# A change to a kernel

A Trainium2 kernel in raw Bass. Each change is traced through the code before it is run; then its result is given, and at the end why.

## The inputs

From the reference program:

~~~python
kernel_name = 'mk_adaln_ffn_d1_seqx_r2_156cc9'
~~~

The reference program's inputs, by name, type and shape:

~~~text
x: float32 [8, 512, 1024]
cond_1: float32 [8, 1]
L0_cond_Wq: float32 [1024, 1024]
L0_cond_Wk: float32 [1024, 1024]
L0_cond_Wv: float32 [1024, 1024]
L0_cond_Wo: float32 [1024, 1024]
L0_ffn_weight: float32 [1024, 1024]
L0_ffn_bias: float32 [1024]
~~~

## The kernel

This version passes the check below. Parts that the changes do not touch are left out, as marked.

~~~python
import concourse.bass as bass
from concourse import mybir
from contextlib import ExitStack
F32 = mybir.dt.float32
F32R = mybir.dt.float32r
BF16 = mybir.dt.bfloat16
ALU = mybir.AluOpType
ACT = mybir.ActivationFunctionType
AX = mybir.AxisListType
P = 128
B, S, D = 8, 512, 1024
DH = 64
KT = D // P
HG = 4
NG = D // DH // HG
EG = HG * DH
# ... lines 17 to 22 left out
MAGIC = 12582912.0
TILES = B * S // P
def due(value):
    return not isinstance(value, int) or value > 0
def apart(eng, passed):
    eng.sem_inc(passed, 1)
def adaln_ffn_kernel(nc, x, xT, cond, wq, wk, wv, wo, wf, bias, out):
# ... lines 30 to 32 left out
    with ExitStack() as ctx:
        def sb(name, shape, dt, scope=ctx):
            return scope.enter_context(nc.sbuf_tensor(name, shape, dt))
        def sem(name):
            return ctx.enter_context(nc.semaphore(name))
# ... lines 38 to 42 left out
        alpha = sb("alpha", [P, 3], F32)
# ... lines 44 to 50 left out
        HALF = D // 2
        CH = KT // 2
# ... lines 53 to 56 left out
        v_tmp = sb("v_tmp", [P, 4, HALF], F32, v_ctx)
        wv_last = sb("wv_last", [P, 3, 2, CH * HALF], F32R, v_ctx)
        xv = sb("xv", [P, 7, 2, CH * P], F32R, v_ctx)
        v_out = sb("v_out", [P, 2, D // DH // 2, 2, DH], F32R, v_ctx)
        v_ctx.close()
        WP = KT * EG
# ... lines 63 to 67 left out
        w_raw_all = sb("w_raw", [P, 2 * WP], F32)
        w_raw = [w_raw_all[:, i * WP:(i + 1) * WP].rearrange("p (k e) -> p k e", e=EG) for i in range(2)]
# ... lines 70 to 98 left out
        proj_ps = [ctx.enter_context(nc.psum_tensor(f"proj_ps{i}", [P, S], F32)) for i in range(2)]
        s_ps = [ctx.enter_context(nc.psum_tensor(f"s_ps{i}", [P, S], F32)) for i in range(2)]
        wf_totals = s_ps[0][:, S - KT:S]
        t_ps = [ctx.enter_context(nc.psum_tensor(f"t_ps{i}", [P, S], F32)) for i in range(2)]
        o_ps = [ctx.enter_context(nc.psum_tensor(f"o_ps{i}", [P, S], F32)) for i in range(2)]
# ... lines 104 to 110 stand in the diff
        x_in = [sem(f"x_in{i}") for i in range(4)]
        x_hi_done = sem("x_hi_done")
        x_lo_done = [sem(f"x_lo_done{i}") for i in range(2)]
# ... lines 114 to 116 left out
        proj_lo_done = sem("proj_lo_done")
# ... lines 118 to 125 left out
        pt_hi_done = sem("pt_hi_done")
        pt_lo_done = sem("pt_lo_done")
        pv_done = sem("pv_done")
# ... lines 129 to 142 stand in the diff
                pe.wait_ge(wqk_lo_done, g * 4 + gi + 1)
            if gi == 0:
                pe.wait_ge(x_lo_done[k % 2], it * (KT // 2) + k // 2 + 1)
            col = slice(n * P, (n + 1) * P)
# ... lines 147 to 149 left out
            for i, (l, r) in enumerate(passes):
                mm = pe.matmul(out, l, r, start=(k == 0 and i == 0), stop=(k == KT - 1 and i == 2))
            if gi == NPROJ - 1:
                mm.then_inc(x_free, 1)
            elif k == KT - 1:
                mm.then_inc(proj_done, 1)
        def proj_ready(eng, it, gi):
            if gi == NPROJ - 1:
                eng.wait_ge(x_free, it * KT + KT)
            else:
                if due(count := it * (NPROJ - 1) + gi + 1):
                    eng.wait_ge(proj_done, count)
        def halves(gi):
            _, blk = groups[gi]
            return [(2 * blk, slice(0, DH), slice(DH, P)), (2 * blk + 1, slice(DH, P), slice(0, DH))]
        def evac_hi(act, it, gi):
            kind, n = groups[gi]
            bank = proj_ps[gi % 2]
            proj_ready(act, it, gi)
            if due(count := (it - 1) * UNITS + (n + 1) * 2 * QT):
                act.wait_ge(s_done, count)
            if kind == "q":
                act.wait_ge(scale_ready, it + 1)
            for head, src, _ in halves(gi):
                if kind == "q":
                    act.activation(q_st[src, head, :], bank[src, :], ACT.Copy,
                                   scale=q_scale[src, 0:1]).then_inc(proj_hi_done, 1)
                else:
                    if head % 2 == 0:
                        if due(count := it * 32):
                            act.wait_ge(k_swapped[n], count)
                    act.activation(k_st[src, head, :], bank[src, :], ACT.Copy).then_inc(proj_hi_done, 1)
        def evac_lo(dve, it, gi):
            kind, n = groups[gi]
            bank = proj_ps[gi % 2]
            for i, (head, src, dst) in enumerate(halves(gi)):
                if due(count := it * NEV + EVAC[gi] - 1 + i):
                    dve.wait_ge(proj_hi_done, count)
                if kind == "q":
                    dve.scalar_tensor_tensor(out=q_st[dst, head, :], in0=bank[src, :], scalar=q_scale[src, 0:1],
                                             in1=q_st[src, head, :].bitcast(F32), op0=ALU.mult,
                                             op1=ALU.subtract).then_inc(proj_lo_done, 1)
                else:
# ... lines 193 to 199 stand in the diff
        def scores(pe, it, u):
            h, qt = divmod(u, QT)
# ... lines 202 to 207 stand in the diff
            q = q_st[:, h, qt * P:(qt + 1) * P]
            pe.matmul(s_ps[u % 2][:, 0:w], q, k_sw[:, h, 0:w], start=True, stop=False)
            pe.matmul(s_ps[u % 2][:, 0:w], q, k_st[:, h, 0:w], start=False, stop=True).then_inc(s_done, 1)
        def mask_max(dve, it, u):
# ... lines 212 to 215 left out
            if due(count := n - 3):
                dve.wait_ge(t_done, count)
            apart(dve, max_may_start)
            dve.tensor_tensor_reduce(prob[:, u % 4, 0:w], s_ps[u % 2][:, 0:w], mask[:, S - w:S], 1.0,
                                     -MASKED, ALU.add, ALU.min, row_min[:, u % 4:u % 4 + 1]).then_inc(max_done, 1)
# ... lines 221 to 230 left out
        def normalise(pool, it, u):
# ... lines 232 to 234 left out
            pool.tensor_tensor(prob[:, u % 4, 0:w], prob[:, u % 4, 0:w],
                               row_inv[:, u % 4:u % 4 + 1].broadcast_to([P, w]), ALU.mult).then_inc(norm_done, 1)
        def transpose(pe, it, u):
# ... lines 238 to 242 left out
            for kb in range(qt + 1):
                mm = pe.transpose(t_ps[u % 2][:, kb * P:(kb + 1) * P], prob[:, u % 4, kb * P:(kb + 1) * P],
                                  ident[:, :])
            mm.then_inc(t_done, 1)
        def pt_view(buf, qt):
            return buf[:, 0:qt + 1, qt * P:(qt + 1) * P]
        def pt_high(act, it, u):
# ... lines 250 to 255 left out
            act.activation(pt_view(pt_hi[h % 2], qt), t_ps[u % 2][:, 0:(qt + 1) * P]
                           .rearrange("p (k q) -> p k q", q=P), ACT.Copy).then_inc(pt_hi_done, 1)
        def pt_low(dve, it, u):
# ... lines 259 to 261 left out
            dve.tensor_tensor(pt_view(pt_lo[h % 2], qt), t_ps[u % 2][:, 0:(qt + 1) * P]
                              .rearrange("p (k q) -> p k q", q=P), pt_view(pt_hi[h % 2], qt).bitcast(F32),
                              ALU.subtract).then_inc(pt_lo_done, 1)
        def times_v(pe, it, h):
# ... lines 266 to 268 left out
            for kb in range(QT):
                q0 = kb * P
                v = v_st[:, kb, h, :]
                for part in (pt_lo, pt_hi):
                    mm = pe.matmul(o_ps[h % 2][:, q0:S], v, part[h % 2][:, kb, q0:S],
                                   start=(kb == 0 and part is pt_lo), stop=(kb == QT - 1 and part is pt_hi))
            mm.then_inc(pv_done, 1)
        def o_lower(act, it, h):
# ... lines 277 to 280 left out
            act.activation(o_low[dst, :], o_ps[h % 2][DH:P, :], ACT.Copy).then_inc(o_low_done, 1)
        def o_add(dve, it, h):
# ... lines 283 to 287 left out
            dve.tensor_tensor(o_sum[h // 2][dst, :], o_ps[h % 2][0:DH, :], o_low[dst, :],
                              ALU.add).then_inc(o_sum_done[h % 2], 1)
        def store_o(sp, it, g, b, blk):
            for parity in range(2):
                sp.wait_ge(o_sum_done[parity], it * NBLK + blk + 2)
            row = g * NBLK + blk
            sp.dma_start(oT[bass.ds(row, 1), :, bass.ds(b, 1), :].rearrange("a p b s -> p (a b s)"), o_sum[blk][:, :]).then_inc(o_out[blk], 16)
        def load_x(sp, it, b):
            for half in x_lo_done:
                if due(count := it * (KT // 2)):
                    sp.wait_ge(half, count)
            for n, arrived in enumerate(x_in):
                ks = slice(n * KT // 4, (n + 1) * KT // 4)
                sp.dma_start(x_raw[:, ks, :], xT[bass.ds(b, 1), :, ks, :].rearrange("a p k s -> p (a k) s"))\
                  .then_inc(arrived, 16)
        def x_high(act, it, k):
            if k % 2 == 0:
                act.wait_ge(x_in[k // 2], (it + 1) * 16)
            if isinstance(it, int) and it == 0:
                act.wait_ge(v_product_done, V_LAST + 3)
            if due(count := (it - 1) * KT + k + 1):
                act.wait_ge(x_free, count)
            act.activation(x_hi[:, k, :], x_raw[:, k, :], ACT.Copy).then_inc(x_hi_done, 1)
        def x_low(eng, it, k):
            if isinstance(it, int) and it == 0:
                eng.wait_ge(v_product_done, V_LAST + 4)
            eng.wait_ge(x_hi_done, it * KT + k + 1)
            eng.tensor_tensor(x_lo[:, k, :], x_raw[:, k, :], x_hi[:, k, :].bitcast(F32),
                              ALU.subtract).then_inc(x_lo_done[k % 2], 1)
        def batch_scale(dve, it, b):
# ... lines 318 to 324 stand in the diff
        def load_v(sp, it, g, b, h):
            if due(count := it * HG - HG + h + 1):
                sp.wait_ge(pv_done, count)
            sp.dma_start(v_st[:, :, h, :].bitcast(F32), v_scr[bass.ds(b, 1), :, :, g, h, :].rearrange("a t p d -> p (a t) d"))\
              .then_inc(v_in[h], 16)
        def load_w(sp, g):
# ... lines 331 to 341 stand in the diff
                eng.tensor_tensor(w_lo[w][:, :, cols], w_raw[w][:, :, cols], w_hi[w][:, :, cols].bitcast(F32),
                                  ALU.subtract).then_inc(wqk_lo_done, 1)
# ... lines 344 to 350 stand in the diff
                    eng.wait_ge(proj_done, it * (NPROJ - 1) + gi + 1)
                eng.activation(w_hi[w][:, :, cols], w_raw[w][:, :, cols], ACT.Copy).then_inc(wqk_hi_done, 1)
        y_ps = [proj_ps, s_ps]
# ... lines 354 to 358 left out
        wf_in = [sem(f"wf_in{i}") for i in range(2)]
        wf_abs_done = sem("wf_abs_done")
        wf_q_done = sem("wf_q_done")
        wf_total = sem("wf_total")
        wf_stored = [sem(f"wf_stored{i}") for i in range(2)]
        wf_q_in = sem("wf_q_in")
        wf_chain = sem("wf_chain")
# ... lines 366 to 388 left out
        def wo_high(act, k):
# ... lines 390 to 394 left out
            act.activation(wo_hi[k], wo_raw[k % 2], ACT.Copy).then_inc(wo_hi_done, 1)
# ... lines 396 to 399 left out
        def load_o(sp, t, p):
# ... lines 401 to 406 left out
            sp.dma_start(o_raw[p].rearrange("p (k s) -> p k s", s=P),
                         oT.rearrange("k p b s -> p k (b s)")[:, :, bass.ds(t * P, P)]).then_inc(o_in[p], 16)
        def o_high(eng, t, p):
            if due(count := (t - p) * 8 + 16):
                eng.wait_ge(o_in[p], count)
            if isinstance(t, int) and t < 2:
                eng.wait_ge(x_free, STEPS * KT)
                eng.activation(o_hi[p], o_raw[p], ACT.Copy).then_inc(o_hi_done, 1)
# ... lines 415 to 419 left out
        def o_low_part(eng, t, p):
            eng.wait_ge(o_hi_done, t + 1)
            eng.tensor_tensor(o_lo[p], o_raw[p], o_hi[p].bitcast(F32), ALU.subtract).then_inc(o_lo_done, 1)
# ... lines 423 to 425 left out
        def attention_out(pe, t, p, half, k):
            first = isinstance(t, int) and t < 2
            if half == 0 and k == 0:
# ... lines 429 to 432 left out
                elif t == 0:
                    pe.wait_ge(proj_lo_done, STEPS * NEV)
# ... lines 435 to 440 left out
            for i, (a, b) in enumerate(((o_lo, wo_hi), (o_hi, wo_lo), (o_hi, wo_hi))):
                mm = pe.matmul(y_ps[p][half][:, :], a[p][:, o], b[k][:, w],
                               start=(k == 0 and i == 0), stop=(k == KT - 1 and i == 2))
            if k == KT - 1:
                mm.then_inc(y_done, 1)
# ... lines 446 to 448 left out
        def quantise(dve, t, p):
# ... lines 450 to 475 left out
            dve.tensor_scalar(y_q[p], y_int[:, :], MAGIC, None, ALU.subtract).then_inc(yq_done, 1)
            dve.tensor_scalar(stats[:, sc:sc + 1], stats[:, sc:sc + 1], alpha[:, 0:1], None, ALU.mult)\
               .then_inc(q_chain, 1)
        def transpose_y(pe, t, p):
# ... lines 480 to 485 left out
            for k in range(KT):
                mm = pe.transpose(yt_ps[:, k * P:(k + 1) * P], y_q[p][:, k * P:(k + 1) * P], identb[:, :])
            mm.then_inc(yt_done, 1)
# ... lines 489 to 494 left out
        def ternary(pe, t, p):
# ... lines 496 to 503 left out
            for half in range(2):
                w = slice(half * HALF, (half + 1) * HALF)
                for k in range(KT):
                    mm = pe.matmul(f_ps[half][:, :], yt_q[:, p, k, :], wf_q[:, k, w],
                                   start=(k == 0), stop=(k == KT - 1))
            mm.then_inc(f_done, 1)
        def load_tile(sp, t, p):
            if isinstance(t, int) and t < 2:
                sp.wait_ge(pv_done, STEPS * HG)
            else:
                if due(count := t - 1):
                    sp.wait_ge(x_bias_done, count)
            sp.dma_start(x_tile[:, p, :], x[bass.ds(t * P, P), :]).then_inc(x_tile_in[p], 16)
        def add_bias(pool, t, p):
            if isinstance(t, int) and t == 0:
                pool.wait_ge(bias_in, 16)
            if due(count := (t - p) * 8 + 16):
                pool.wait_ge(x_tile_in[p], count)
            if due(count := t - 1):
                pool.wait_ge(res_done, count)
            pool.tensor_tensor(x_bias[:, p, :], x_tile[:, p, :], bias_bc[:, :], ALU.add).then_inc(x_bias_done, 1)
        def finish(dve, t, p):
# ... lines 526 to 528 left out
            if due(count := (t - p) * 8 + 1):
                dve.wait_ge(out_done[p], count)
            for half in range(2):
                w = slice(half * HALF, (half + 1) * HALF)
                r = dve.scalar_tensor_tensor(out=res[:, p, w], in0=f_ps[half][:, :],
                                             scalar=stats[:, 3 * p + 2:3 * p + 3], in1=x_bias[:, p, w],
                                             op0=ALU.mult, op1=ALU.add)
            r.then_inc(res_done, 1)
        def store(sp, t, p):
            sp.wait_ge(res_done, t + 1)
            sp.dma_start(out[bass.ds(t * P, P), :], res[:, p, :]).then_inc(out_done[p], 16)
        def pairs(eng, body, end=TILES // 2):
            with eng.Fori(1, end) as i:
# ... lines 542 to 552 stand in the diff
        wv_in = [sem(f"wv_in{i}") for i in range(len(V_PIECES))]
        wv_hi_done = sem("wv_hi_done")
        wv_lo_done = sem("wv_lo_done")
        wv_sum_done = sem("wv_sum_done")
        ws_hi_done = sem("ws_hi_done")
        ws_lo_done = {c: sem(f"ws{c}_lo_done") for c in (S4, S2, S1, S3)}
# ... lines 559 to 564 stand in the diff
        v_ur_done = sem("v_ur_done")
        v_sum_done = sem("v_sum_done")
        v_hi_done = sem("v_hi_done")
        v_lo_done = sem("v_lo_done")
        v_stored = [sem(f"v_stored{i}") for i in range(2)]
        def wv_view(c, part):
            return (wv_first if c < 4 else wv_last)[:, c % 4, part, :].rearrange("p (k e) -> p k e", e=HALF)
        def wv_quad(i, j):
            return wv_raw[:, j * CH:(j + 1) * CH, i * HALF:(i + 1) * HALF]
        def xv_quad(n, i, j):
            return xv_raw[:, n % 2, j, i * CH * P:(i + 1) * CH * P]
        V_TMP_A, V_TMP_U, V_TMP_R, V_TMP_P = range(4)
# ... lines 577 to 589 stand in the diff
                  .then_inc(xv_in[n % 2], 16)
        def load_xv_first(sp, i):
            for j in range(2):
                sp.dma_start(xv_quad(0, i, j).rearrange("p (k s) -> p k s", s=P),
                             xT[0, :, i * CH:(i + 1) * CH, 2 * j * P:(2 * j + 1) * P]).then_inc(xv_first_in[i], 16)
        def load_wv(sp, i):
            for k in range(*V_PIECES[i]):
# ... lines 597 to 603 stand in the diff
        def wv_split(eng, k, low):
            for i, c in enumerate((A11, A21_PLAIN) if k < CH else (A12, A22)):
                raw = wv_raw[:, k, i * HALF:(i + 1) * HALF]
                if low:
                    eng.wait_ge(wv_hi_done, 2 * k + i + 1)
                    eng.tensor_tensor(wv_view(c, 1)[:, k % CH, :], raw, wv_view(c, 0)[:, k % CH, :].bitcast(F32),
                                      ALU.subtract).then_inc(wv_lo_done, 1)
                else:
                    eng.activation(wv_view(c, 0)[:, k % CH, :], raw, ACT.Copy).then_inc(wv_hi_done, 1)
        WV_SUM_PLACE = {S1: (1, 1), S3: (1, 0), S2: (0, 0), S4: (0, 1)}
        WV_SUM_COUNT = {S1: 1, S3: 2, S2: 3, S4: 4}
        WS_HI_COUNT = {S4: 1, S2: 2, S1: 3, S3: 4}
        def wv_sums(dve):
            a11, a12, a21, a22 = wv_quad(0, 0), wv_quad(0, 1), wv_quad(1, 0), wv_quad(1, 1)
            dve.wait_ge(wv_lo_done, 2 * KT)
            dve.tensor_tensor(a22, a21, a22, ALU.add).then_inc(wv_sum_done, 1)
            dve.tensor_tensor(a21, a11, a21, ALU.subtract).then_inc(wv_sum_done, 1)
            dve.wait_ge(wv_sum_done, 2)
            dve.tensor_tensor(a11, a22, a11, ALU.subtract).then_inc(wv_sum_done, 1)
            dve.wait_ge(wv_sum_done, 3)
            dve.tensor_tensor(a12, a12, a11, ALU.subtract).then_inc(wv_sum_done, 1)
# ... lines 625 to 651 stand in the diff
                                  ALU.subtract).then_inc(xv_lo_done, 1)
# ... lines 653 to 670 stand in the diff
            pool.wait_ge(xv_lo_done, base + B22 + 1)
            pool.wait_ge(xv_sum_done, done + 2)
            pool.tensor_tensor(b22, b22, b11, ALU.subtract).then_inc(xv_sum_done, 1)
# ... lines 674 to 709 stand in the diff
                pe.wait_ge(v_copy_done, done + 1)
            elif c == S1:
                bank = bank_z
                pe.wait_ge(v_sum_done, done + 1)
            elif c == S3:
                bank = bank_x[n % 2]
                pe.wait_ge(v_copy_done, done + 2)
            else:
                bank = bank_z
                pe.wait_ge(v_copy_done, done + 3)
            for k in range(CH):
                ks = slice(k * P, (k + 1) * P)
                for m, (xp, wp) in enumerate(((1, 0), (0, 1), (0, 0))):
                    mm = pe.matmul(bank[:, :], xv[:, c, xp, ks], wv_view(c, wp)[:, k, :],
                                   start=(k == 0 and m == 0 and c not in (S2, S3)), stop=(k == CH - 1 and m == 2),
                                   skip_group_check=(c in (S2, S3)))
# ... lines 726 to 764 stand in the diff
        def v_low(dve, n, q):
            dve.wait_ge(v_hi_done, 4 * n + q + 1)
            dve.tensor_tensor(v_out[:, q % 2, :, 1, :], v_source(n, q), v_out[:, q % 2, :, 0, :].bitcast(F32),
# ... lines 768 to 774 stand in the diff
            sp.dma_start(wf_tmp[n % 2], wf[:, n % KT, :]).then_inc(wf_in[n % 2], 16)
        def wf_abs(act, k):
            act.wait_ge(wf_in[k % 2], (k // 2 + 1) * 16)
            act.activation(wf_tmp[k % 2], wf_tmp[k % 2], ACT.Abs, accum_out=wf_sums[:, k:k + 1])\
               .then_inc(wf_abs_done, 1)
        def wf_add_partitions(pe):
            pe.wait_ge(wf_abs_done, KT)
            pe.wait_ge(v_lo_done, 4)
            pe.matmul(wf_totals, ones[:, :], wf_sums[:, :], start=True, stop=True).then_inc(wf_total, 1)
        def wf_scale(dve):
            dve.wait_ge(wf_total, 1)
            dve.tensor_reduce(alpha[:, 2:3], wf_totals, AX.X, ALU.add).then_inc(wf_chain, 1)
            dve.wait_ge(wf_chain, 1)
            dve.tensor_scalar(alpha[:, 0:1], alpha[:, 2:3], 1.0 / (D * D), EPS, ALU.mult, ALU.max)\
               .then_inc(wf_chain, 1)
# ... lines 790 to 805 stand in the diff
        def load_wf_q(sp):
            sp.wait_ge(wqk_lo_done, 4 * NG)
            sp.dma_start(wf_q, wf_scr).then_inc(wf_q_in, 16)
        def v_sp(sp):
# ... lines 810 to 813 left out
                load_wv(sp, i)
            load_xv(sp, 1)
            sp.dma_start(cond_bc[:, :], cond.rearrange("b a -> a b").broadcast_to([P, B])).then_inc(cond_in, 16)
# ... lines 817 to 828 stand in the diff
                    load_wf(sp, 1)
                    load_w(sp, 0)
                if WF_ABS_FROM <= n < WF_ABS_FROM + KT // 2:
                    for k in range(2):
                        load_wf(sp, 2 * (n - WF_ABS_FROM) + 2 + k)
                if WF_FROM <= n < WF_FROM + KT:
                    k = n - WF_FROM
# ... lines 836 to 848 stand in the diff
                v_product(pe, n, S4)
                v_product(pe, n, A12)
                v_product(pe, n, S2)
                v_product(pe, n, S1)
                v_product(pe, n, S3)
                v_product(pe, n, A22)
        def v_act(act):
# ... lines 856 to 883 stand in the diff
                    for gi in range(4):
                        split_w_qk(act, -1, 0, gi, False)
                xv_split(act, n + 1, B22, False)
                xv_split(act, n + 1, B21, False)
                v_high(act, n, 0)
                v_copy(act, n, V_TMP_U)
                if n == PAIRS - 1:
                    for k in range(KT):
                        x_high(act, 0, k)
                xv_split(act, n + 1, T2, False)
                v_copy(act, n, V_TMP_R)
                xv_split(act, n + 1, T1, False)
                xv_split(act, n + 1, T3, False)
                v_high(act, n, 1)
                v_high(act, n, 2)
                v_copy(act, n, V_TMP_P)
                xv_split(act, n + 1, T4, False)
                v_high(act, n, 3)
                if WF_ABS_FROM <= n < WF_ABS_FROM + KT // 2:
                    for k in range(2):
                        wf_abs(act, 2 * (n - WF_ABS_FROM) + k)
# ... lines 905 to 934 stand in the diff
                    split_w_qk(dve, -1, 0, 1, True)
# ... lines 936 to 941 stand in the diff
                    split_w_qk(dve, -1, 0, 3, True)
# ... lines 943 to 948 stand in the diff
                if n == PAIRS - 1:
                    x_low(dve, 0, 4)
                    x_low(dve, 0, 6)
                v_low(dve, n, 1)
                v_low(dve, n, 2)
# ... lines 954 to 966 stand in the diff
                v_ur(pool, n)
            for k in range(3, KT, 2):
# ... lines 969 to 983 left out
        def pe_step(pe, old, now, nxt, qk_for=None, late_for=None, last=False):
            o, n, g = old and old[0], now and now[0], now and now[1]
            def J(gi, *ks):
                if now:
                    for k in ks:
                        project(pe, n, g, gi, k)
            def S(u):
                if u >= 6 and old:
                    scores(pe, o, u)
                elif u < 6 and now:
# ... lines 994 to 1045 left out
            J(2, 2, 3)
            YY(6)
            S(15)
            T(12)
            J(2, 4, 5)
            if not old:
                pe.wait_ge(v_sum_done, 4 * (PAIRS - 1))
            S(0)
            T(13)
            YY(7)
            PV(2)
            J(2, 6)
            S(1)
# ... lines 1059 to 1077 left out
        def act_step(act, old, now, nxt, qk_for=None, late_for=None, last=False):
            o, n, x = old and old[0], now and now[0], nxt and nxt[0]
# ... lines 1080 to 1172 left out
        def dve_step(dve, old, now, nxt, qk_for=None, late_for=None, last=False):
            o, n, x = old and old[0], now and now[0], nxt and nxt[0]
            ending = last and not now
            def M(u):
                if u >= 6 and old:
                    mask_max(dve, o, u)
                elif u < 6 and now:
                    mask_max(dve, n, u)
            def I(u):
                if u >= 5 and old:
                    invert(dve, o, u)
                elif u < 5 and now:
                    invert(dve, n, u)
            def L(u):
                if u >= 2 and old:
                    pt_low(dve, o, u)
                elif u < 2 and now:
# ... lines 1190 to 1196 left out
            def X(*ks):
                if nxt:
                    for k in ks:
# ... lines 1200 to 1202 left out
                    split_w_qk(dve, n, qk_for, gi, True)
            def WO(k):
                if ending:
# ... lines 1206 to 1211 stand in the diff
            if now and old:
                x_low(dve, n, 6)
            WO(2)
# ... lines 1215 to 1258 left out
            OA(2)
            if ending:
                quantise(dve, 0, 0)
# ... lines 1262 to 1269 stand in the diff
            L(15)
            X(0)
            I(2)
# ... lines 1273 to 1287 left out
        def pool_step(pool, old, now, nxt, qk_for=None, late_for=None, last=False):
            o, n, x = old and old[0], now and now[0], nxt and nxt[0]
# ... lines 1290 to 1306 left out
        def sp_step(sp, old, now, nxt, qk_for=None, late_for=None, last=False):
# ... lines 1308 to 1336 left out
            if now and not old:
                for slot in v_stored:
                    sp.wait_ge(slot, PAIRS * 2 * 16)
# ... lines 1340 to 1352 left out
        def _(sp):
# ... lines 1354 to 1366 left out
            for blk in range(NBLK):
                sp.wait_ge(o_out[blk], STEPS * 16 + 1)
# ... lines 1369 to 1413 left out
        def _(pool):
# ... lines 1415 to 1423 left out
            pool.affine_select(out=mask[:, S - P:S], in_=mask[:, S - P:S], compare_op=ALU.is_ge, fill=-MASKED,
                               base=0, pattern=[[-1, P]], channel_multiplier=1).then_inc(fills, 1)
# ... lines 1426 to 1458 left out
~~~

## The check

Each version is built for the chip and then run in the instruction-level simulator with its race detector on. The run must end, and the outputs must be finite and agree with the reference within bounds. A version can fail by a data race, a semaphore race, a deadlock, NaN or inf, wrong values, a read of memory that it has not written, or a refusal by the build. The simulator fills memory that was never written with NaN and refuses most reads of bytes that still belong to an earlier tile.

## Change 1, to the kernel above

~~~diff
--- before.py
+++ after.py
@@ -104,7 +104,7 @@
         const_ready = sem("const_ready")
         cond_in = sem("cond_in")
         scale_ready = sem("scale_ready")
-        w_in = [sem(f"w{n}_in") for n in "qk"]
+        w_in = [sem(f"w{n}_in") for n in "kq"]
         v_in = [sem(f"v_in{h}") for h in range(HG)]
         wqk_hi_done = sem("wqk_hi_done")
         wqk_lo_done = sem("wqk_lo_done")
@@ -129,14 +129,14 @@
         o_low_done = sem("o_low_done")
         o_sum_done = [sem(f"o_sum_done{i}") for i in range(2)]
         o_out = [sem(f"o_out{i}") for i in range(NBLK)]
-        groups = [("q", 0), ("k", 0), ("q", 1), ("k", 1)]
+        groups = [("k", 0), ("q", 0), ("k", 1), ("q", 1)]
         NPROJ = len(groups)
         EVAC = [2, 4, 6, 8]
         NEV = EVAC[-1]
         def project(pe, it, g, gi, k):
             kind, n = groups[gi]
             bank = proj_ps[gi % 2]
-            w = "qkv".index(kind)
+            w = "kq".index(kind)
             if k == 0:
                 if due(count := it * NEV + (EVAC[gi - 2] if gi >= 2 else EVAC[gi + NPROJ - 2] - NEV)):
                     pe.wait_ge(proj_lo_done, count)
@@ -193,7 +193,7 @@
                     dve.tensor_tensor(k_st[dst, head, :], bank[src, :], k_st[src, head, :].bitcast(F32),
                                       ALU.subtract).then_inc(proj_lo_done, 1)
         def swap_k(sp, it, blk):
-            sp.wait_ge(proj_lo_done, it * NEV + EVAC[2 * blk + 1])
+            sp.wait_ge(proj_lo_done, it * NEV + EVAC[2 * blk])
             heads = slice(2 * blk, 2 * blk + 2)
             sp.dma_start(k_sw[0:DH, heads, :].bitcast(F32), k_st[DH:P, heads, :].bitcast(F32)).then_inc(k_swapped[blk], 16)
             sp.dma_start(k_sw[DH:P, heads, :].bitcast(F32), k_st[0:DH, heads, :].bitcast(F32)).then_inc(k_swapped[blk], 16)
@@ -202,6 +202,7 @@
             n = it * UNITS + u
             if u % (2 * QT) == 0:
                 pe.wait_ge(k_swapped[h // 2], (it + 1) * 32)
+                pe.wait_ge(proj_lo_done, it * NEV + EVAC[h // 2 * 2 + 1])
             if due(count := n - 1):
                 pe.wait_ge(max_done, count)
             w = (qt + 1) * P
@@ -318,7 +319,7 @@
             if isinstance(it, int) and it == 0:
                 dve.wait_ge(cond_in, 16)
             else:
-                if due(count := (it - 1) * NEV + EVAC[2]):
+                if due(count := (it - 1) * NEV + EVAC[3]):
                     dve.wait_ge(proj_lo_done, count)
             dve.tensor_scalar(q_scale[:, 0:1], cond_bc[:, bass.ds(b, 1)], 4.0, -float(DH) ** -0.5,
                               ALU.min, ALU.mult).then_inc(scale_ready, 1)
@@ -331,11 +332,11 @@
             if due(count := 4 * g):
                 sp.wait_ge(wqk_lo_done, count)
             for n in range(2):
-                sp.dma_start(w_raw[n][:, :, :], (wq, wk)[n][bass.ds(g, 1), :, :, :]
+                sp.dma_start(w_raw[n][:, :, :], (wk, wq)[n][bass.ds(g, 1), :, :, :]
                              .rearrange("a p k e -> p (a k) e")).then_inc(w_in[n], 16)
         def split_w_qk(eng, it, g, gi, low):
             kind, blk = groups[gi]
-            w = "qkv".index(kind)
+            w = "kq".index(kind)
             cols = slice(blk * P, (blk + 1) * P)
             if low:
                 eng.wait_ge(wqk_hi_done, g * 4 + gi + 1)
@@ -344,7 +345,7 @@
             else:
                 eng.wait_ge(w_in[w], (g + 1) * 16)
                 if isinstance(it, int) and it < 0:
-                    eng.wait_ge(v_product_done, V_LAST + (1 if kind == "q" else 2))
+                    eng.wait_ge(v_product_done, V_LAST + w + 1)
                 elif gi == NPROJ - 1:
                     eng.wait_ge(x_free, it * KT + KT)
                 else:
@@ -542,11 +543,12 @@
                 for p in range(2):
                     body(i * 2 + p, p)
         PAIRS = TILES // 2
-        V_LAST = 7 * (PAIRS - 2)
+        PLAIN = 2
+        V_LAST = 7 * (PAIRS - PLAIN - 1)
         A11, S4, A12, S2, S1, S3, A22 = range(7)
         B11, B22, B21, T2, T1, T3, T4 = range(7)
         A21_PLAIN = S3
-        B_PLAIN = [[T2, T1], [T3, T4]]
+        B_PLAIN = [[[T2, T1], [T3, T4]], [[B11, B21], [B22, T2]]]
         V_PIECES = [(0, 1), (1, 2), (2, 4), (4, 6), (6, 8)]
         xv_in = [sem(f"xv_in{i}") for i in range(2)]
         xv_first_in = [sem(f"xv_first_in{i}") for i in range(2)]
@@ -559,6 +561,7 @@
         xv_hi_done = sem("xv_hi_done")
         xv_lo_done = sem("xv_lo_done")
         xv_sum_done = sem("xv_sum_done")
+        v_half_done = sem("v_half_done")
         v_plain_done = sem("v_plain_done")
         v_product_done = sem("v_product_done")
         v_copy_done = sem("v_copy_done")
@@ -577,13 +580,14 @@
         bank_x, bank_w, bank_z = o_ps, t_ps[0], t_ps[1]
         V_RESULT = [(0, 0, V_TMP_A), (1, 1, V_TMP_R), (1, 0, V_TMP_U), (0, 1, V_TMP_P)]
         V_RESULT_PLAIN = [(0, 0), (0, 1), (1, 0), (1, 1)]
-        def plain_bank(j, i):
-            return (s_ps, proj_ps)[j][i]
+        PLAIN_BANKS = [s_ps + proj_ps, [bank_x[0], bank_w, bank_z, bank_x[1]]]
+        def xv_count(n):
+            return 4 * n if n < PLAIN else 4 * PLAIN + 7 * (n - PLAIN)
+        def v_first(n):
+            return 4 * (n - PLAIN)
         def load_xv(sp, n):
-            if n == 2:
-                sp.wait_ge(xv_lo_done, 4)
-            elif n > 2:
-                sp.wait_ge(xv_lo_done, 4 + 7 * (n - 2))
+            if n >= 2:
+                sp.wait_ge(xv_lo_done, xv_count(n - 1))
             for j in range(2):
                 t = (n % 2 + 2 * j) * P
                 sp.dma_start(xv_raw[:, n % 2, j, :].rearrange("p (k s) -> p k s", s=P), xT[n // 2, :, :, t:t + P])\
@@ -597,7 +601,7 @@
                 sp.dma_start(wv_raw[:, k, :].rearrange("p (g e) -> p g e", e=EG), wv[:, :, k, :].rearrange("g p e -> p g e"))\
                   .then_inc(wv_in[i], 16)
         def store_v(sp, n, q):
-            j, i = V_RESULT_PLAIN[q] if n == 0 else V_RESULT[q][:2]
+            j, i = V_RESULT_PLAIN[q] if n < PLAIN else V_RESULT[q][:2]
             sp.wait_ge(v_lo_done, 4 * n + q + 1)
             sp.dma_start(v_scr[n // 2, n % 2 + 2 * j, :, 2 * i:2 * i + 2, :, :].rearrange("p g h d -> p (g h d)"),
                          v_out[:, q % 2, :, :, :].rearrange("p h a d -> p (h a d)").bitcast(F32)).then_inc(v_stored[q % 2], 16)
@@ -625,27 +629,32 @@
         def ws_high(act, c):
             act.wait_ge(wv_sum_done, WV_SUM_COUNT[c])
             if c == A21_PLAIN:
-                act.wait_ge(v_plain_done, 4)
+                act.wait_ge(v_plain_done, 4 * PLAIN)
             act.activation(wv_view(c, 0), wv_quad(*WV_SUM_PLACE[c]), ACT.Copy).then_inc(ws_hi_done, 1)
         def ws_low(eng, c):
             eng.wait_ge(ws_hi_done, WS_HI_COUNT[c])
             eng.tensor_tensor(wv_view(c, 1), wv_quad(*WV_SUM_PLACE[c]), wv_view(c, 0).bitcast(F32),
                               ALU.subtract).then_inc(ws_lo_done[c], 1)
         XV_PLACE = [(0, 0), (1, 1), (1, 0), (1, 1), (0, 0), (0, 1), (1, 0)]
-        def xv_split_plain(eng, i, j, low):
-            c = B_PLAIN[i][j]
-            n = 2 * i + j
+        def xv_split_plain(eng, p, i, j, low):
+            c = B_PLAIN[p][i][j]
+            n = 4 * p + (2 * i + j if p == 0 else i + 2 * j)
             if low:
                 eng.wait_ge(xv_hi_done, n + 1)
-                eng.tensor_tensor(xv[:, c, 1, :], xv_quad(0, i, j), xv[:, c, 0, :].bitcast(F32),
+                eng.tensor_tensor(xv[:, c, 1, :], xv_quad(p, i, j), xv[:, c, 0, :].bitcast(F32),
                                   ALU.subtract).then_inc(xv_lo_done, 1)
+                return
+            if p == 0:
+                eng.wait_ge(xv_first_in[i], 32)
             else:
-                eng.wait_ge(xv_first_in[i], 32)
-                eng.activation(xv[:, c, 0, :], xv_quad(0, i, j), ACT.Copy).then_inc(xv_hi_done, 1)
+                eng.wait_ge(xv_in[1], 32)
+                if c == T2:
+                    eng.wait_ge(v_half_done, 1)
+            eng.activation(xv[:, c, 0, :], xv_quad(p, i, j), ACT.Copy).then_inc(xv_hi_done, 1)
         def xv_split(eng, n, c, low):
             if n >= PAIRS:
                 return
-            count = 4 + 7 * (n - 1) + c
+            count = xv_count(n) + c
             if low:
                 eng.wait_ge(xv_hi_done, count + 1)
                 eng.tensor_tensor(xv[:, c, 1, :], xv_quad(n, *XV_PLACE[c]), xv[:, c, 0, :].bitcast(F32),
@@ -653,18 +662,22 @@
                 return
             if c == 0:
                 eng.wait_ge(xv_in[n % 2], (n + 1) // 2 * 32)
-            if n > 1:
-                eng.wait_ge(v_product_done, 7 * (n - 2) + c + 1)
-            elif c == T2:
+            if n > PLAIN:
+                eng.wait_ge(v_product_done, 7 * (n - PLAIN - 1) + c + 1)
+            elif c in (B11, B22):
+                eng.wait_ge(v_plain_done, 6)
+            elif c in (B21, T2):
+                eng.wait_ge(v_plain_done, 4 * PLAIN)
+            else:
                 eng.wait_ge(v_plain_done, 4)
             if c >= T2:
-                eng.wait_ge(xv_sum_done, 4 * (n - 1) + {T1: 1, T3: 2, T2: 3, T4: 4}[c])
+                eng.wait_ge(xv_sum_done, v_first(n) + {T1: 1, T3: 2, T2: 3, T4: 4}[c])
             eng.activation(xv[:, c, 0, :], xv_quad(n, *XV_PLACE[c]), ACT.Copy).then_inc(xv_hi_done, 1)
         def xv_sums(pool, n):
             if n >= PAIRS:
                 return
             b11, b12, b21, b22 = xv_quad(n, 0, 0), xv_quad(n, 0, 1), xv_quad(n, 1, 0), xv_quad(n, 1, 1)
-            base, done = 4 + 7 * (n - 1), 4 * (n - 1)
+            base, done = xv_count(n), v_first(n)
             pool.wait_ge(xv_lo_done, base + B11 + 1)
             pool.tensor_tensor(b11, b12, b11, ALU.subtract).then_inc(xv_sum_done, 1)
             pool.tensor_tensor(b12, b22, b12, ALU.subtract).then_inc(xv_sum_done, 1)
@@ -674,36 +687,53 @@
             pool.wait_ge(xv_lo_done, base + B21 + 1)
             pool.wait_ge(xv_sum_done, done + 3)
             pool.tensor_tensor(b21, b21, b22, ALU.subtract).then_inc(xv_sum_done, 1)
+        def v_plain_slice(pe, p, j, i, k):
+            c, a = B_PLAIN[p][k // CH][j], (A11, A21_PLAIN, A12, A22)[2 * (k // CH) + i]
+            ks = slice(k % CH * P, (k % CH + 1) * P)
+            for m, (xp, wp) in enumerate(((1, 0), (0, 1), (0, 0))):
+                mm = pe.matmul(PLAIN_BANKS[p][2 * j + i][:, :], xv[:, c, xp, ks], wv_view(a, wp)[:, k % CH, :],
+                               start=(k == 0 and m == 0), stop=(k == KT - 1 and m == 2))
+            return mm
         def v_plain(pe):
             for k in range(KT):
                 pe.wait_ge(wv_lo_done, 2 * k + 2)
                 if k % CH == 0:
                     pe.wait_ge(xv_lo_done, 2 * (k // CH) + 2)
-                ks = slice(k % CH * P, (k % CH + 1) * P)
                 for j in range(2):
-                    c = B_PLAIN[k // CH][j]
-                    for i, a in enumerate((A11, A21_PLAIN) if k < CH else (A12, A22)):
-                        for m, (xp, wp) in enumerate(((1, 0), (0, 1), (0, 0))):
-                            mm = pe.matmul(plain_bank(j, i)[:, :], xv[:, c, xp, ks], wv_view(a, wp)[:, k % CH, :],
-                                           start=(k == 0 and m == 0), stop=(k == KT - 1 and m == 2))
+                    for i in range(2):
+                        mm = v_plain_slice(pe, 0, j, i, k)
                         if k == KT - 1:
                             mm.then_inc(v_plain_done, 1)
+                if k == CH - 1:
+                    mm.then_inc(v_half_done, 1)
+            for j in range(2):
+                pe.wait_ge(xv_lo_done, 4 + 2 * j + 2)
+                for i in range(2):
+                    for k in range(KT):
+                        mm = v_plain_slice(pe, 1, j, i, k)
+                    mm.then_inc(v_plain_done, 1)
         def v_product(pe, n, c):
-            done = 4 * (n - 1)
-            pe.wait_ge(xv_lo_done, 4 + 7 * (n - 1) + c + 1)
-            if n == 1 and c in ws_lo_done:
+            done = v_first(n)
+            pe.wait_ge(xv_lo_done, xv_count(n) + c + 1)
+            if n == PLAIN and c in ws_lo_done:
                 pe.wait_ge(ws_lo_done[c], 1)
             if c == A11:
                 bank = bank_x[n % 2]
-                if due(count := done - 4):
-                    pe.wait_ge(v_sum_done, count)
+                if n < PLAIN + 2:
+                    pe.wait_ge(v_lo_done, 4 + (1 if n % 2 == 0 else 4))
+                else:
+                    pe.wait_ge(v_sum_done, done - 4)
             elif c == S4:
                 bank = bank_w
-                if due(count := done - 1):
-                    pe.wait_ge(v_sum_done, count)
+                if n == PLAIN:
+                    pe.wait_ge(v_lo_done, 4 + 2)
+                else:
+                    pe.wait_ge(v_sum_done, done - 1)
             elif c == A12:
                 bank = bank_z
-                if due(done):
+                if n == PLAIN:
+                    pe.wait_ge(v_lo_done, 4 + 3)
+                else:
                     pe.wait_ge(v_copy_done, done)
             elif c == S2:
                 bank = bank_x[n % 2]
@@ -726,39 +756,39 @@
             mm.then_inc(v_product_done, 1)
         def v_copy(act, n, which):
             c, bank = [(A11, bank_x[n % 2]), (S2, bank_x[n % 2]), (S1, bank_z), (A22, bank_z)][which]
-            act.wait_ge(v_product_done, 7 * (n - 1) + c + 1)
-            if n > 1:
+            act.wait_ge(v_product_done, 7 * (n - PLAIN) + c + 1)
+            if n > PLAIN:
                 act.wait_ge(v_lo_done, 4 * (n - 1) + {V_TMP_A: 1, V_TMP_R: 2, V_TMP_U: 3, V_TMP_P: 4}[which])
             act.activation(v_tmp[:, which, :], bank[:, :], ACT.Copy).then_inc(v_copy_done, 1)
         def v_sum(dve, n, q):
             place = V_RESULT[q][2]
             if q == 0:
                 bank = bank_z
-                dve.wait_ge(v_product_done, 7 * (n - 1) + A12 + 1)
-                dve.wait_ge(v_copy_done, 4 * (n - 1) + 1)
+                dve.wait_ge(v_product_done, 7 * (n - PLAIN) + A12 + 1)
+                dve.wait_ge(v_copy_done, v_first(n) + 1)
             elif q == 1:
                 bank = bank_x[n % 2]
-                dve.wait_ge(v_product_done, 7 * (n - 1) + S3 + 1)
-                dve.wait_ge(v_ur_done, n)
+                dve.wait_ge(v_product_done, 7 * (n - PLAIN) + S3 + 1)
+                dve.wait_ge(v_ur_done, n - PLAIN + 1)
             elif q == 2:
                 bank = bank_w
-                dve.wait_ge(v_ur_done, n)
+                dve.wait_ge(v_ur_done, n - PLAIN + 1)
             else:
                 bank = bank_x[n % 2]
-                dve.wait_ge(v_copy_done, 4 * n)
+                dve.wait_ge(v_copy_done, v_first(n) + 4)
             dve.tensor_tensor(v_tmp[:, place, :], bank[:, :], v_tmp[:, place, :], ALU.add).then_inc(v_sum_done, 1)
         def v_ur(pool, n):
-            pool.wait_ge(v_copy_done, 4 * (n - 1) + 3)
+            pool.wait_ge(v_copy_done, v_first(n) + 3)
             pool.tensor_tensor(v_tmp[:, V_TMP_U, :], v_tmp[:, V_TMP_U, :], v_tmp[:, V_TMP_R, :], ALU.add)\
                 .then_inc(v_ur_done, 1)
         def v_source(n, q):
-            src = plain_bank(*V_RESULT_PLAIN[q])[:, :] if n == 0 else v_tmp[:, V_RESULT[q][2], :]
+            src = PLAIN_BANKS[n][q][:, :] if n < PLAIN else v_tmp[:, V_RESULT[q][2], :]
             return src.rearrange("p (h d) -> p h d", d=DH)
         def v_high(act, n, q):
-            if n == 0:
-                act.wait_ge(v_plain_done, q + 1)
+            if n < PLAIN:
+                act.wait_ge(v_plain_done, 4 * n + q + 1)
             else:
-                act.wait_ge(v_sum_done, 4 * (n - 1) + q + 1)
+                act.wait_ge(v_sum_done, v_first(n) + q + 1)
             if due(count := (2 * n + q // 2) * 16):
                 act.wait_ge(v_stored[q % 2], count)
             act.activation(v_out[:, q % 2, :, 0, :], v_source(n, q), ACT.Copy).then_inc(v_hi_done, 1)
@@ -768,7 +798,7 @@
                               ALU.subtract).then_inc(v_lo_done, 1)
         wf_tmp = [x_raw_all[:, i * D:(i + 1) * D] for i in range(2)]
         wf_out = [x_raw_all[:, 2 * D + i * D // 2:2 * D + (i + 1) * D // 2].bitcast(BF16) for i in range(2)]
-        WF_ABS_FROM, WF_FROM = 2, 6
+        WF_ABS_FROM, WF_FROM = 3, 7
         def load_wf(sp, n):
             if n >= 2:
                 sp.wait_ge(*((wf_abs_done, n - 1) if n < KT + 2 else (wf_q_done, n - 1 - KT)))
@@ -790,16 +820,21 @@
             dve.wait_ge(wf_chain, 2)
             dve.reciprocal(alpha[:, 1:2], alpha[:, 0:1]).then_inc(wf_chain, 1)
             dve.wait_ge(wf_chain, 3)
-        def wf_ternary(dve, k):
+        def wf_ternary(dve, k, part):
+            if not 0 <= k < KT:
+                return
             raw = wf_tmp[k % 2]
-            dve.wait_ge(wf_in[k % 2], ((KT + k) // 2 + 1) * 16)
-            if k >= 2:
-                dve.wait_ge(wf_stored[k % 2], k // 2 * 16)
-            dve.tensor_scalar(raw, raw, alpha[:, 1:2], MAGIC, ALU.mult, ALU.add).then_inc(wf_chain, 1)
-            dve.wait_ge(wf_chain, 4 + 2 * k)
-            dve.tensor_scalar(raw, raw, MAGIC, 1.0, ALU.subtract, ALU.min).then_inc(wf_chain, 1)
-            dve.wait_ge(wf_chain, 5 + 2 * k)
-            dve.tensor_scalar(wf_out[k % 2], raw, -1.0, None, ALU.max).then_inc(wf_q_done, 1)
+            if part == 0:
+                dve.wait_ge(wf_in[k % 2], ((KT + k) // 2 + 1) * 16)
+                if k >= 2:
+                    dve.wait_ge(wf_stored[k % 2], k // 2 * 16)
+                dve.tensor_scalar(raw, raw, alpha[:, 1:2], MAGIC, ALU.mult, ALU.add).then_inc(wf_chain, 1)
+            elif part == 1:
+                dve.wait_ge(wf_chain, 4 + 2 * k)
+                dve.tensor_scalar(raw, raw, MAGIC, 1.0, ALU.subtract, ALU.min).then_inc(wf_chain, 1)
+            else:
+                dve.wait_ge(wf_chain, 5 + 2 * k)
+                dve.tensor_scalar(wf_out[k % 2], raw, -1.0, None, ALU.max).then_inc(wf_q_done, 1)
         def store_wf(sp, k):
             sp.wait_ge(wf_q_done, k + 1)
             sp.dma_start(wf_scr[:, k, :], wf_out[k % 2]).then_inc(wf_stored[k % 2], 16)
@@ -817,12 +852,19 @@
             load_xv(sp, 2)
             for q in range(4):
                 store_v(sp, 0, q)
-            for n in range(1, PAIRS):
+            load_xv(sp, 3)
+            for q in range(4):
+                store_v(sp, 1, q)
+            for n in range(PLAIN, PAIRS):
                 if n + 2 < PAIRS:
                     load_xv(sp, n + 2)
+                if n == PAIRS - 1:
+                    for slot in wf_stored:
+                        sp.wait_ge(slot, KT // 2 * 16)
+                    load_x(sp, 0, 0)
                 for q in range(4):
                     store_v(sp, n, q)
-                if n == 1:
+                if n == PLAIN:
                     for c in (S4, S2, S1, S3):
                         sp.wait_ge(ws_lo_done[c], 1)
                     load_wf(sp, 0)
@@ -836,13 +878,9 @@
                     store_wf(sp, k)
                     if k + 2 < KT:
                         load_wf(sp, KT + k + 2)
-                if n == WF_FROM + KT:
-                    for slot in wf_stored:
-                        sp.wait_ge(slot, KT // 2 * 16)
-                    load_x(sp, 0, 0)
         def v_pe(pe):
             v_plain(pe)
-            for n in range(1, PAIRS):
+            for n in range(PLAIN, PAIRS):
                 v_product(pe, n, A11)
                 if n == WF_FROM:
                     wf_add_partitions(pe)
@@ -856,28 +894,36 @@
             load_wv(act, 0)
             for i, (k0, k1) in enumerate(V_PIECES):
                 if i == 0:
-                    xv_split_plain(act, 0, 0, False)
-                    xv_split_plain(act, 0, 1, False)
+                    xv_split_plain(act, 0, 0, 0, False)
+                    xv_split_plain(act, 0, 0, 1, False)
                 if i == 2:
-                    xv_split_plain(act, 1, 0, False)
-                    xv_split_plain(act, 1, 1, False)
+                    xv_split_plain(act, 0, 1, 0, False)
+                    xv_split_plain(act, 0, 1, 1, False)
                 act.wait_ge(wv_in[i], 16 * (k1 - k0))
                 for k in range(k0, k1):
                     wv_split(act, k, False)
-            xv_split(act, 1, B11, False)
-            xv_split(act, 1, B22, False)
-            xv_split(act, 1, B21, False)
+            xv_split_plain(act, 1, 0, 0, False)
+            xv_split_plain(act, 1, 1, 0, False)
+            xv_split_plain(act, 1, 0, 1, False)
+            xv_split_plain(act, 1, 1, 1, False)
+            for q in range(4):
+                v_high(act, 0, q)
             ws_high(act, S4)
             ws_high(act, S2)
             ws_high(act, S1)
-            xv_split(act, 1, T2, False)
-            xv_split(act, 1, T1, False)
+            xv_split(act, 2, B11, False)
+            xv_split(act, 2, B22, False)
+            for q in range(2):
+                v_high(act, 1, q)
+            xv_split(act, 2, B21, False)
+            xv_split(act, 2, T2, False)
+            v_high(act, 1, 2)
+            xv_split(act, 2, T1, False)
             ws_high(act, S3)
-            xv_split(act, 1, T3, False)
-            xv_split(act, 1, T4, False)
-            for q in range(4):
-                v_high(act, 0, q)
-            for n in range(1, PAIRS):
+            v_high(act, 1, 3)
+            xv_split(act, 2, T3, False)
+            xv_split(act, 2, T4, False)
+            for n in range(PLAIN, PAIRS):
                 v_copy(act, n, V_TMP_A)
                 xv_split(act, n + 1, B11, False)
                 if n == PAIRS - 1:
@@ -905,30 +951,41 @@
         def v_dve(dve):
             for i, (k0, k1) in enumerate(V_PIECES):
                 if i == 0:
-                    xv_split_plain(dve, 0, 0, True)
-                    xv_split_plain(dve, 0, 1, True)
+                    xv_split_plain(dve, 0, 0, 0, True)
+                    xv_split_plain(dve, 0, 0, 1, True)
                 if i == 2:
-                    xv_split_plain(dve, 1, 0, True)
-                    xv_split_plain(dve, 1, 1, True)
+                    xv_split_plain(dve, 0, 1, 0, True)
+                    xv_split_plain(dve, 0, 1, 1, True)
                 for k in range(k0, k1):
                     wv_split(dve, k, True)
-            xv_split(dve, 1, B11, True)
-            xv_split(dve, 1, B22, True)
-            xv_split(dve, 1, B21, True)
+            xv_split_plain(dve, 1, 0, 0, True)
+            xv_split_plain(dve, 1, 1, 0, True)
+            xv_split_plain(dve, 1, 0, 1, True)
+            xv_split_plain(dve, 1, 1, 1, True)
             wv_sums(dve)
+            for q in range(4):
+                v_low(dve, 0, q)
             ws_low(dve, S4)
             ws_low(dve, S2)
-            xv_split(dve, 1, T2, True)
             ws_low(dve, S1)
-            xv_split(dve, 1, T1, True)
+            xv_split(dve, 2, B11, True)
+            xv_split(dve, 2, B22, True)
+            for q in range(2):
+                v_low(dve, 1, q)
+            xv_split(dve, 2, B21, True)
+            xv_split(dve, 2, T2, True)
+            v_low(dve, 1, 2)
+            xv_split(dve, 2, T1, True)
             ws_low(dve, S3)
-            xv_split(dve, 1, T3, True)
-            xv_split(dve, 1, T4, True)
-            for q in range(4):
-                v_low(dve, 0, q)
-            for n in range(1, PAIRS):
+            v_low(dve, 1, 3)
+            xv_split(dve, 2, T3, True)
+            xv_split(dve, 2, T4, True)
+            for n in range(PLAIN, PAIRS):
                 xv_split(dve, n + 1, B11, True)
                 xv_split(dve, n + 1, B22, True)
+                if n == WF_FROM:
+                    wf_scale(dve)
+                wf_ternary(dve, n - WF_FROM, 0)
                 if n == PAIRS - 1:
                     batch_scale(dve, 0, 0)
                     split_w_qk(dve, -1, 0, 0, True)
@@ -936,6 +993,7 @@
                 v_sum(dve, n, 0)
                 xv_split(dve, n + 1, B21, True)
                 v_low(dve, n, 0)
+                wf_ternary(dve, n - WF_FROM, 1)
                 xv_split(dve, n + 1, T2, True)
                 if n == PAIRS - 1:
                     split_w_qk(dve, -1, 0, 2, True)
@@ -943,6 +1001,7 @@
                     x_low(dve, 0, 0)
                     x_low(dve, 0, 2)
                 xv_split(dve, n + 1, T1, True)
+                wf_ternary(dve, n - WF_FROM, 2)
                 v_sum(dve, n, 1)
                 v_sum(dve, n, 2)
                 xv_split(dve, n + 1, T3, True)
@@ -954,13 +1013,9 @@
                 v_sum(dve, n, 3)
                 xv_split(dve, n + 1, T4, True)
                 v_low(dve, n, 3)
-                if n == WF_FROM:
-                    wf_scale(dve)
-                if WF_FROM <= n < WF_FROM + KT:
-                    wf_ternary(dve, n - WF_FROM)
         def v_pool(pool):
-            xv_sums(pool, 1)
-            for n in range(1, PAIRS):
+            xv_sums(pool, PLAIN)
+            for n in range(PLAIN, PAIRS):
                 xv_sums(pool, n + 1)
                 if n == PAIRS - 1:
                     x_low(pool, 0, 1)
@@ -1206,6 +1261,8 @@
                     wo_low(dve, k)
             if old:
                 evac_lo(dve, o, 3)
+                if now:
+                    batch_scale(dve, n, now[2])
             L(2)
             I(5)
             M(6)
@@ -1262,8 +1319,6 @@
             M(1)
             L(14)
             V(2)
-            if nxt:
-                batch_scale(dve, *nxt)
             I(1)
             M(2)
             W(1)
~~~

### Trace

1. The diff, hunk by hunk:
   - `w_in` names become "kq".
   - `groups` becomes k0, q0, k1, q1, with matching `w` indices in `project`, `split_w_qk` and `load_w`.
   - `swap_k` now waits `EVAC[2 * blk]`.
   - `scores` gains a wait on `proj_lo_done`.
   - `batch_scale` waits `EVAC[3]`, and its call moves in `dve_step`.
   - `PLAIN = 2`; `V_LAST` is recomputed; `B_PLAIN` becomes two tables.
   - A semaphore `v_half_done` is added.
   - `PLAIN_BANKS`, `xv_count` and `v_first` replace the old formulas.
   - `load_xv`, `store_v`, `ws_high`, `xv_split*`, `xv_sums`, `v_plain`, `v_product`, `v_copy`, `v_sum`, `v_ur` and `v_high` are rebased.
   - `WF_*` become 3 and 7; `wf_ternary` is cut into three parts.
   - `load_x(sp, 0, 0)` moves to `n == PAIRS - 1`.
   - The loops of `v_sp`, `v_pe`, `v_act`, `v_dve` and `v_pool` start at `PLAIN`.

2. Group order. `k` is w index 0, and `load_w` fills `w_raw[0]` from `wk`, so the names agree. `EVAC` is [2, 4, 6, 8]; k block 0 ends at 2, k block 1 at 6, and `EVAC[2 * blk]` gives 2 and 6. The q block ends at 4 and 8; the new `scores` wait uses `EVAC[h // 2 * 2 + 1]`, which is 4 for heads 0 and 1 and 8 for heads 2 and 3. The q operand is covered.

3. `batch_scale`. Does the rewrite of `q_scale` meet a reader of the old step? The last q group is now gi 3, and the wait is `(it - 1) * 8 + 8`, the full count of the old step. `evac_lo` itself waits for `proj_hi_done`, so the ScalarE readers are finished too. The position directly after `evac_lo(dve, o, 3)` fits. `now[2]` as the batch index rests on a tuple built in left-out lines.

4. Plain pair 1, operand slots. `B_PLAIN[1]` uses B11 and B22 for j=0, B21 and T2 for j=1. Only T2 was used by pair 0, in its first half. Does the T2 overwrite wait? `eng.wait_ge(v_half_done, 1)` is met by the last matmul at k=3, and the Trainium skill states that matmuls complete in program order. The counts n = 4 + i + 2j run 4, 5, 6, 7 in the issue order of both `v_act` and `v_dve`. PE waits 6 and then 8. This closes.

5. Pair 2 splits. B11 and B22 wait `v_plain_done` 6 (pair 0 gives 4, j=0 of pair 1 gives 2); B21 and T2 wait 8; T1, T3 and T4 wait 4, their only users being pair 0. `xv_count(2)` is 8, `xv_count(3)` is 15. `xv_in[0]` for n=2 needs 32, from one `load_xv(2)`; n=3 needs 64 on `xv_in[1]`, from loads 1 and 3. `load_xv(3)` waits 8, when pair 1's raw buffer has been read. The weight slot S3 that held A21 waits `4 * PLAIN` = 8.

6. PSUM banks. Pair 1 fills `bank_x[0]`, `bank_w`, `bank_z`, `bank_x[1]` for q = 0 to 3. The first Strassen users wait `v_lo_done` 5 (A11 n=2), 6 (S4), 7 (A12) and 8 (A11 n=3), exactly those evacuations. `v_low` follows `v_high` by `v_hi_done`, so both readers are past.

7. Evacuation order at the start. `v_high(0, 2)` needs `v_stored[0]` 16, from `store_v(0, 0)`, which needs `v_lo_done` 1; VectorE reaches it after `wv_sums`, which needs only `wv_lo_done` 16. `v_high(1, 2)` needs 48, from `store_v(1, 0)`, issued after `load_xv(3)` (`xv_lo_done` 8). No cycle appears.

8. The wf chain. `wf_abs` runs at n = 3..6 and reaches 8. At n=7 PE runs `wf_add_partitions` after A11, and `s_ps[0]` was freed by `v_lo_done` 4. VectorE waits there in `wf_scale` after two splits; their ScalarE halves need products A11 and S4 of n=7. S4 follows the wf matmul and needs `v_sum_done` 19, already reached in n=6. `wf_chain` stands at 3, then 4, 5, 6, and so on; the part waits 4 + 2k and 5 + 2k match. The last ternary is n=14, so `load_x` at n=15 finds both `wf_stored` at 64 once the stores land.

9. Totals of the rebased semaphores, with the readers outside the V phase. PAIRS is 32 // 2 = 16.
   - `v_product_done` ends at 7·14 = 98. `V_LAST` is 7·13 = 91, so the waits at `V_LAST` + 1..4 are reachable.
   - `v_stored` per slot ends at 2·16·16 = 512, and `sp_step` waits `PAIRS * 2 * 16` = 512. All 16 pairs still store, so this agrees.
   - `v_sum_done` is incremented by `v_sum`, four times per n. The VectorE loop is now `for n in range(PLAIN, PAIRS)`, n = 2..15, 14 trips, so the total is 56. Before, it was n = 1..15, 60.

10. Who waits on the old total? `pe_step` has, unchanged: `if not old:` / `pe.wait_ge(v_sum_done, 4 * (PAIRS - 1))`, that is 60. Is the line touched by any hunk? The hunks near it are at the end of `v_dve` and the start of `v_pool`, and in `dve_step`, so it stays. Could another instruction supply the last four? The only printed increment is `.then_inc(v_sum_done, 1)` in `v_sum`, called for q = 0..3 in `v_dve`; the plain pairs go through `v_high` and `v_low` straight from PSUM and never call it.

11. Effect. In the first attention step `old` is empty, so PE reaches this wait ahead of `S(0)`, with `v_sum_done` stopped at 56. PE never issues `scores(0, 0)`, `s_done` stays short, and VectorE, ScalarE and the stores behind it stall in turn. This holds on every schedule.

12. Weighing. The V-phase reuse of T2, S3 and the four banks closes by the waits quoted, and no race was found on the way to the stalled wait. The forecast is a hang: PE waits for 60 on a semaphore that can reach only 56.

Verdict before the run: it deadlocks (chance of passing: 2 in 100).

### Result

The version deadlocked.

~~~text
DeadlockException: Deadlock detected!
simulate(): machine quiescent with 21 timeline(s) still parked — deadlock:
  core 0 I-12765: parked on SemWait { wait: SyncWait { sync_type: semaphore, id: 128, ant_name: Some("inv_done"), wait_mode: sem_ge_imm, wait_value: Some(1), wait_reg: None }, receive_overhead_ns: 35 }
  core 0 I-2720: parked on SemWait { wait: SyncWait { sync_type: semaphore, id: 195, ant_name: Some("v_sum_done"), wait_mode: sem_ge_imm, wait_value: Some(60), wait_reg: None }, receive_overhead_ns: 12 }
  core 0 I-327: parked on SemWait { wait: SyncWait { sync_type: semaphore, id: 121, ant_name: Some("proj_lo_done"), wait_mode: sem_ge_reg, wait_value: None, wait_reg: Some("SP_tmp_324") }, receive_overhead_ns: 0 }
[cut]
~~~

## Trying a fix

Steps 9 to 11 found it: I-2720 is parked on `v_sum_done` at 60, the old `4 * (PAIRS - 1)`, while `v_sum` on n = 2..15 gives 56. The `inv_done` and `proj_lo_done` lines belong to other waiters; the list is cut. The stale count needs `PAIRS - PLAIN`.

~~~diff
--- before.py
+++ after.py
@@ -1105,5 +1105,5 @@
             J(2, 4, 5)
             if not old:
-                pe.wait_ge(v_sum_done, 4 * (PAIRS - 1))
+                pe.wait_ge(v_sum_done, 4 * (PAIRS - PLAIN))
             S(0)
             T(13)
~~~

The wait becomes 56, the exact total of `v_sum_done`, so it still requires the last sum of pair 15 and is met once that lands. The printed waits on `v_product_done` and `v_stored` already agree with their totals. The risk is what the stall hid: the new group order and the moved `batch_scale`, whose `now[2]` is likely the batch but rests on left-out lines. The run should pass. Chance of passing: 90 in 100.

The patched version passed the check.

The run confirms that 56 is reached and that no other fault in the check hid behind the stall; the patched version was not run on a chip. The patch cures the fault: PE still waits for the last `v_sum` of pair 15, so the wait is neither loosened nor widened, and no part of the change is given up. The one edit was tested alone. That `now[2]` is the batch is an assumption: the lines that build the tuple are left out.

## Why change 1 failed

The rule that decides: a wait above the highest value that its increments can reach never ends. It follows from the code's counts; the Trainium skill's page on debugging hangs names unsatisfiable semaphore waits as a cause, so a chip would hang too (not run). Before the change the loop of `v_dve` ran n = 1 to 15, and its 60 increments equalled the wait.

The trace in hindsight. The forecast was right. Step 10 decided it: it set the unchanged wait in `pe_step` against the total that step 9 counted.

One false step: step 7 says `wv_sums` "needs only `wv_lo_done` 16". It also waits for `wv_sum_done` 2 and 3, both met by its own earlier instructions, so nothing changes.

Step 3 rests on a tuple built in left-out lines for `now[2]`. The failing run does not settle that doubt, since PE stops in the first step; the patched version, which keeps the same `batch_scale` call and passes, supports it. It also supports the closures in steps 4 to 8.

To carry over. When a change alters how often a semaphore is incremented, here by shortening a loop, recount its final total and compare it with every wait on that semaphore, including waits in later phases that the diff does not touch and that still hold the old count, here as `4 * (PAIRS - 1)`.
